# A change to a kernel

A Trainium2 kernel in raw Bass. Each change is traced through the code before it is run; then its result is given, and at the end why.

## The inputs

From the reference program:

~~~python
kernel_name = 'mk_seq_preln_d2_jaxref_r8_6b8b0d'
~~~

The reference program's inputs, by name, type and shape:

~~~text
L0_attn_x: float32 [4, 512, 128]
L0_attn_Wd_q_w: float32 [128, 64]
L0_attn_Wd_q_b: float32 [64]
L0_attn_Wu_q_w: float32 [64, 128]
L0_attn_Wu_q_b: float32 [128]
L0_attn_Wq_r_w: float32 [64, 128]
L0_attn_Wq_r_b: float32 [128]
L0_attn_Wk_r_w: float32 [128, 128]
L0_attn_Wk_r_b: float32 [128]
L0_attn_Wd_kv_w: float32 [128, 64]
L0_attn_Wd_kv_b: float32 [64]
L0_attn_Wu_k_w: float32 [64, 128]
L0_attn_Wu_k_b: float32 [128]
L0_attn_Wu_v_w: float32 [64, 128]
L0_attn_Wu_v_b: float32 [128]
L0_attn_Wo_w: float32 [128, 128]
L0_attn_Wo_b: float32 [128]
L0_ffn_Wqkv: float32 [6, 128, 3072]
L0_ffn_q_scale: float32 [6, 64]
L0_ffn_k_scale: float32 [6, 64]
L0_ffn_Wo: float32 [6, 1024, 128]
L0_ffn_ln_g: float32 [6, 128]
L0_ffn_ln_b: float32 [6, 128]
L0_ffn_W1: float32 [6, 128, 682]
L0_ffn_b1: float32 [6, 682]
L0_ffn_W2: float32 [6, 341, 128]
L0_ffn_b2: float32 [6, 128]
L1_attn_wq: float32 [128, 128]
L1_attn_bq: float32 [128]
L1_attn_wk: float32 [128, 128]
L1_attn_bk: float32 [128]
L1_attn_wv: float32 [128, 128]
L1_attn_bv: float32 [128]
L1_attn_wo: float32 [128, 128]
L1_attn_bo: float32 [128]
L1_ffn_gate_w: float32 [16, 128]
L1_ffn_w1: float32 [16, 128, 512]
L1_ffn_w2: float32 [16, 512, 128]
~~~

## The kernel

This version passes the check below. Parts that the changes do not touch are left out, as marked.

~~~python
from contextlib import ExitStack
import concourse.bass as bass
from concourse import mybir
import numpy as np
F32 = mybir.dt.float32
BF16 = mybir.dt.bfloat16
U32 = mybir.dt.uint32
I32 = mybir.dt.int32
ALU = mybir.AluOpType
ACT = mybir.ActivationFunctionType
AX = mybir.AxisListType
P = 128
BATCH, SEQ = 4, 512
TILES = SEQ // P
# ... lines 15 to 22 left out
DEPTH, LH, LD, WIN = 6, 16, 64, 32
PAIRS = LH // 2
INNER = LH * LD
FF = int(P * 4 * 2 / 3)
FCH = [(0, 128), (128, 128), (256, FF - 256)]
# ... lines 28 to 32 left out
class Chain:
    def __init__(self, eng, sem, start):
        self.eng, self.sem, self.value = eng, sem, start
    def link(self, ins):
        ins.then_inc(self.sem, 1)
        self.value = self.value + 1
        self.eng.wait_ge(self.sem, self.value)
def build(nc, I, out):
    with ExitStack() as ctx:
        def sb(name, shape, dt=F32):
            return ctx.enter_context(nc.sbuf_tensor(name, shape, dt))
        def sem(name):
            return ctx.enter_context(nc.semaphore(name))
        bank = ctx.enter_context(nc.psum_tensor("bank", [P, 8, 512], F32))
        xT = sb("xT", [P, BATCH, SEQ])
        zT = sb("zT", [P, BATCH, SEQ])
        ident = sb("ident", [P, P])
# ... lines 50 to 58 left out
        maskw = sb("maskw", [P, 2, P], BF16)
        maskr = sb("maskr", [P, 512], BF16)
# ... lines 61 to 72 left out
        bias = sb("bias", [P, 16])
        wqkv = sb("wqkv", [P, 3 * INNER])
        wol = sb("wol", [P, PAIRS, P])
        w1 = sb("w1", [P, 2 * FF])
        w2 = sb("w2", [P, 3, P])
        lb = sb("lb", [P, 10])
        qks = sb("qks", [P, 2, LD])
        rotCl = sb("rotCl", [P, TILES, 2 * LD])
        rotSl = sb("rotSl", [P, TILES, 2 * LD])
        xc = sb("xc", [P, SEQ])
        sqn = sb("sqn", [P, SEQ])
        rstd = sb("rstd", [P, SEQ])
        xn = sb("xn", [P, SEQ])
        tick = sb("tick", [P, 1])
        eps = sb("eps", [P, 1])
        xs = sb("xs", [P, WIN + SEQ])
        xf = sb("xf", [P, SEQ])
        kD = sb("kD", [P, 2, PAIRS, 2, WIN + P])
        qT = sb("qT", [P, 2, PAIRS, P])
        vbuf = sb("vbuf", [P, 4096])
        vD = vbuf[:, :].rearrange("p (w c r d) -> p w c r d", w=4, c=PAIRS, r=2)
        v2 = vbuf[:, :].rearrange("p (b w t) -> p b w t", b=2, w=4)
        big = sb("big", [P, 4, 2048])
        rotA, qn, _, rotB = (big[:, j, :] for j in range(4))
        sq = rotA
        mask_f = big[:, 2, 0:768]
        sc = sb("sc", [P, 4, 1024])
        oTl = sb("oTl", [P, PAIRS, SEQ])
        small = sb("small", [P, 8, 32])
        gates = sb("gates", [P, 3, SEQ])
        hT = sb("hT", [P, 3, SEQ])
# ... lines 104 to 130 left out
        init, zeros_set, settled, masks_set = sem("init"), sem("zeros_set"), sem("settled"), sem("masks_set")
        x_tr, x_in = sem("x_tr"), sem("x_in")
        ln_mean, ln_c, ln_sq, ln_var, ln_r, ln_i, ln_out = (
            sem(n) for n in ("ln_mean", "ln_c", "ln_sq", "ln_var", "ln_r", "ln_i", "ln_out"))
        step_done = sem("step_done")
        a_lat, a_latc, a_q, a_k, a_v, a_vc = (sem(n) for n in ("a_lat", "a_latc", "a_q", "a_k", "a_v", "a_vc"))
        a_qf, a_kf, a_ch, a_rc = sem("a_qf"), sem("a_kf"), sem("a_ch"), sem("a_rc")
        x_sum = sem("x_sum")
# ... lines 139 to 146 stand in the diff
            sem(n) for n in ("l_ra", "l_yq", "l_yk", "l_tr", "l_trc", "l_s", "l_e", "l_p"))
        l_pt, l_ptc, l_pv, l_on, l_ot, l_oc, l_wo, l_res, l_xf, l_fn = (
            sem(n) for n in ("l_pt", "l_ptc", "l_pv", "l_on", "l_ot", "l_oc", "l_wo", "l_res", "l_xf", "l_fn"))
        f_h, f_g, f_hd, f_y = sem("f_h"), sem("f_g"), sem("f_hd"), sem("f_y")
# ... lines 151 to 156 left out
        m_xo, m_fin, m_out = sem("m_xo"), sem("m_fin"), sem("m_out")
        block = ctx.enter_context(nc.Block())
        def settle(eng):
            eng.sem_inc(settled, 1)
        def ln_tensor(pe, k, src, b0, b1):
# ... lines 162 to 174 stand in the diff
            act.wait_ge(ln_var, k + 1)
            act.activation(rstd[:, :], bank[:, b1, :], ACT.Sqrt, bias=eps[:, 0:1]).then_inc(ln_r, 1)
        const_loads = [
            (mean_w[:, :], I["c_mean"]), (ropeC[:, :, :], I["c_ropeC"]), (ropeS[:, :, :], I["c_ropeS"]),
# ... lines 179 to 185 left out
        weight_loads = [
# ... lines 187 to 199 left out
            (bias[:, 12:13], col("L1_attn_bk")), (bias[:, 13:14], col("bk_swapped")),
            (bias[:, 14:15], col("L1_attn_bv")), (bias[:, 15:16], col("L1_attn_bo")),
            (gw[:, :], I["gate_t"]),
        ]
# ... lines 204 to 210 stand in the diff
            sp.dma_start(big[:, 0, :].rearrange("p (a d) -> p a d", d=P), xrows).then_inc(ld_x, 16)
            for dst, src in const_loads + weight_loads:
                sp.dma_start(dst, src).then_inc(ld_c, 16)
            sp.wait_ge(zeros_set, 1)
            for j in range(5):
# ... lines 216 to 228 stand in the diff
                sp.dma_start(w2[:, 0:2, :], I["L0_ffn_W2"][l, 0:256, :].rearrange("(a p) d -> p a d", p=P)).then_inc(ld_f, 16)
                sp.dma_start(w2[0:FCH[2][1], 2, :], I["L0_ffn_W2"][l, 256:FF, :]).then_inc(ld_f, 16)
                for j, name in enumerate(("L0_ffn_ln_g", "L0_ffn_ln_b", "L0_ffn_b2")):
                    sp.dma_start(lb[:, j:j + 1], I[name][l, :].rearrange("(p o) -> p o", o=1)).then_inc(ld_f, 16)
                for j in range(6):
# ... lines 234 to 241 stand in the diff
            for e in range(NE):
                if e >= 2:
                    sp.wait_ge(m_h, e - 1)
                    sp.wait_ge(m_y, e - 1)
                sp.dma_start(ew1[:, e % 2, :], I["L1_ffn_w1"][e]).then_inc(m_w[e % 2], 16)
                sp.dma_start(ew2[:, e % 2, :, :], I["L1_ffn_w2"][e].rearrange("(f p) d -> p f d", p=P)).then_inc(m_w[e % 2], 16)
# ... lines 248 to 254 stand in the diff
            pool.memset(xs[:, 0:WIN + 1], 0.0).then_inc(init, 1)
            pool.memset(xf[:, 0:1], 0.0).then_inc(init, 1)
            pool.memset(kD[:, 0, :, :, :], 0.0).then_inc(init, 1)
            pool.memset(kD[:, 1, :, :, :], 0.0).then_inc(init, 1)
# ... lines 259 to 261 left out
                pool.memset(big[:, 1, :], 0.0).then_inc(a_clr, 1)
                pool.memset(va[:, :, :, AD + 1:], 0.0).then_inc(a_clr, 1)
                pool.memset(va[:, :, :, AD:AD + 1], 1.0).then_inc(a_clr, 1)
# ... lines 265 to 270 stand in the diff
                with pool.Fori(0, BATCH) as b:
# ... lines 272 to 277 stand in the diff
                        h = LD // 2
                        pool.tensor_tensor(r4[:, :, :, 0:h], q4[:, :, :, h:], tab[:, :, :, 0:h], ALU.mult).then_inc(l_rb, 1)
                        pool.tensor_tensor(r4[:, :, :, h:], q4[:, :, :, 0:h], tab[:, :, :, h:], ALU.mult).then_inc(l_rb, 1)
                        pool.wait_ge(l_ra, T + 1)
# ... lines 282 to 307 left out
        def _(pe):
# ... lines 309 to 316 left out
            def attention(a):
                base = ATT1 if a else 0
                with pe.Fori(0, BATCH) as b:
# ... lines 320 to 376 left out
                    for u in range(UNITS):
# ... lines 378 to 384 left out
                        for g in range(4):
                            m = pe.matmul(bank[32 * g:32 * g + AV, 6 + j % 2, :], va[:, kt, HG * g + j, :],
                                          pT[:, u % 2, g, :], start=(kt == 0), stop=(kt == TILES - 1),
                                          tile_position=(0, 32 * g))
# ... lines 389 to 398 left out
                    pe.matmul(bank[:, 5, :], wo[:, a, :], oT, start=True, stop=True).then_inc(a_wo, 1)
            attention(0)
            with pe.Fori(0, BATCH) as b:
# ... lines 402 to 525 stand in the diff
                k = MOE0 + b
                pe.wait_ge(step_done, k + 1)
                ln_tensor(pe, k, xT[:, b, :], 0, 1)
            pe.wait_ge(step_done, MOE0 + BATCH + 1)
# ... lines 530 to 575 left out
        def _(act):
            def attention(a):
                base = ATT1 if a else 0
                with act.Fori(0, BATCH) as b:
# ... lines 580 to 599 left out
                    act.activation(oT, bank[:, 4, :], ACT.Identity,
                                   bias=bias[:, 8 + 6 * a:9 + 6 * a]).then_inc(a_otc, 1)
# ... lines 602 to 605 left out
            act.wait_ge(init, 6)
            attention(0)
            act.wait_ge(m_zero, 5 * 16)
# ... lines 609 to 664 stand in the diff
                ln_scalar(act, MOE0 + b, 1)
            act.wait_ge(m_tk, 1)
            for q in range(4):
                act.activation(xtok[:, 4 * q:4 * q + 4, :], bank[:, 3 + q, :].rearrange("p (a d) -> p a d", d=P), ACT.Copy).then_inc(m_tkc, 1)
# ... lines 669 to 683 left out
        def _(dve):
            NEWTON = 2 + 3 * 3
            def inverse_root(ch, out, s):
                u = small[:, 5, :]
                ch.link(dve.tensor_scalar(s, s, 1e-24, None, ALU.max))
                ch.link(dve.tensor_scalar(out.bitcast(I32), s.bitcast(I32), -0.5, float(0x5F3759DF), ALU.mult, ALU.add))
                for _ in range(3):
                    ch.link(dve.scalar_tensor_tensor(out=u, in0=s, scalar=-0.5, in1=out, op0=ALU.mult, op1=ALU.mult))
                    ch.link(dve.tensor_tensor(u, u, out, ALU.mult))
                    ch.link(dve.scalar_tensor_tensor(out=out, in0=u, scalar=1.5, in1=out, op0=ALU.add, op1=ALU.mult))
            def attention(a):
                base = ATT1 if a else 0
                with dve.Fori(0, BATCH) as b:
# ... lines 697 to 699 left out
                    ch = Chain(dve, a_ch, n * 7)
                    for which in range(2):
# ... lines 702 to 708 left out
                        dst = (qf, kf)[which]
# ... lines 710 to 761 left out
            with dve.Fori(0, BATCH) as b:
                k = SEED + b
                dve.wait_ge(step_done, k + 1)
# ... lines 765 to 772 stand in the diff
                                  qk2.unsqueeze(1).broadcast_to([P, TILES, 2, LD]), ALU.mult).then_inc(l_tab, 1)
                for lo in range(2):
                    o, s = (slice(0, h), slice(h, LD)) if lo == 0 else (slice(h, LD), slice(0, h))
                    dve.tensor_tensor(rotSl[:, :, :].rearrange("p c (a d) -> p c a d", a=2)[:, :, :, o],
                                      rotS[:, :, :].rearrange("p c (a d) -> p c a d", a=2)[:, :, :, o],
# ... lines 778 to 853 stand in the diff
            dve.wait_ge(x_sum, BATCH)
            attention(1)
            with dve.Fori(0, BATCH) as b:
# ... lines 857 to 868 left out
            ch = Chain(dve, m_ch, 0)
# ... lines 870 to 940 left out
    scale = (base[None, :].astype(np.float64) ** power[:, None].astype(np.float64)).astype(f).astype(np.float64)
# ... lines 942 to 990 left out
~~~

## The check

Each version is built for the chip and then run in the instruction-level simulator with its race detector on. The run must end, and the outputs must be finite and agree with the reference within bounds. A version can fail by a data race, a semaphore race, a deadlock, NaN or inf, wrong values, a read of memory that it has not written, or a refusal by the build. The simulator fills memory that was never written with NaN and refuses most reads of bytes that still belong to an earlier tile.

## Change 1, to the kernel above

~~~diff
--- before.py
+++ after.py
@@ -139,8 +139,8 @@
         a_clr, a_s, a_mx, a_t, a_q2, a_st, a_p, a_pv, a_oc, a_ob = (
             sem(n) for n in ("a_clr", "a_s", "a_mx", "a_t", "a_q2", "a_st", "a_p", "a_pv", "a_oc", "a_ob"))
         a_on, a_ot, a_otc, a_wo = sem("a_on"), sem("a_ot"), sem("a_otc"), sem("a_wo")
-        ld_qkv, ld_o, ld_f = sem("ld_qkv"), sem("ld_o"), sem("ld_f")
-        l_chr, l_chs, l_tab, l_kh = sem("l_chr"), sem("l_chs"), sem("l_tab"), sem("l_kh")
+        ld_qkv, ld_f = sem("ld_qkv"), sem("ld_f")
+        l_chr, l_chs, l_tab, l_kh, l_trs = sem("l_chr"), sem("l_chs"), sem("l_tab"), sem("l_kh"), sem("l_trs")
         l_xs, l_qk, l_v, l_sq, l_vc, l_qn, l_rb = (
             sem(n) for n in ("l_xs", "l_qk", "l_v", "l_sq", "l_vc", "l_qn", "l_rb"))
         l_ra, l_yq, l_yk, l_tr, l_trc, l_s, l_e, l_p = (
@@ -162,13 +162,17 @@
             pe.matmul(bank[:, b0, :], mean_w[:, :], src, start=True, stop=True).then_inc(ln_mean, 1)
             pe.wait_ge(ln_sq, k + 1)
             pe.matmul(bank[:, b1, :], mean_w[:, :], sqn[:, :], start=True, stop=True).then_inc(ln_var, 1)
-        def ln_vector(dve, k, src, dst, b0, b1):
+        def ln_centre(dve, k, src, b0):
             dve.wait_ge(ln_mean, k + 1)
             dve.tensor_tensor(xc[:, :], src, bank[:, b0, :], ALU.subtract).then_inc(ln_c, 1)
+        def ln_scale(dve, k, dst):
             dve.wait_ge(ln_r, k + 1)
             dve.reciprocal(sqn[:, :], rstd[:, :]).then_inc(ln_i, 1)
             dve.wait_ge(ln_i, k + 1)
             dve.tensor_tensor(dst, xc[:, :], sqn[:, :], ALU.mult).then_inc(ln_out, 1)
+        def ln_vector(dve, k, src, dst, b0, b1):
+            ln_centre(dve, k, src, b0)
+            ln_scale(dve, k, dst)
         def ln_scalar(act, k, b1):
             act.wait_ge(ln_c, k + 1)
             act.activation(sqn[:, :], xc[:, :], ACT.Square).then_inc(ln_sq, 1)
@@ -204,7 +208,7 @@
         xrows = I["L0_attn_x"].rearrange("a (c p) d -> p (a c) d", p=P)
         LOADED = 16 * (len(const_loads) + len(weight_loads))
         SEED, LAYER0, ATT1, MOE0 = BATCH, 2 * BATCH, (2 + DEPTH) * BATCH, (3 + DEPTH) * BATCH
-        NIT = DEPTH * BATCH
+        LDQ, LDF = 3 * 16, 13 * 16
         @block.sync
         def _(sp):
             sp.dma_start(ident[:, :], I["c_ident"]).then_inc(ld_x, 16)
@@ -216,13 +220,20 @@
                 sp.dma_start(disp[j * 512:(j + 1) * 512, :].rearrange("(p r) d -> p (r d)", r=4),
                              oTl[:, 0, :]).then_inc(m_zero, 16)
             def load_layer(l, first):
-                sp.wait_ge(l_v, l * (4 * TILES * BATCH))
-                settle(sp)
-                sp.wait_ge(l_qk, l * (TILES * BATCH))
-                settle(sp)
+                if not first:
+                    sp.wait_ge(l_v, l * (4 * TILES * BATCH))
+                    settle(sp)
+                    sp.wait_ge(l_qk, l * (TILES * BATCH))
+                    settle(sp)
                 sp.dma_start(wqkv[:, :], I["L0_ffn_Wqkv"][l, :, :]).then_inc(ld_qkv, 16)
-                sp.wait_ge(l_wo, l * BATCH)
-                sp.dma_start(wol[:, :, :], I["L0_ffn_Wo"][l, :, :].rearrange("(a p) d -> p a d", p=P)).then_inc(ld_o, 16)
+                if not first:
+                    sp.wait_ge(l_tab, l * 3)
+                    settle(sp)
+                for j, name in enumerate(("L0_ffn_q_scale", "L0_ffn_k_scale")):
+                    sp.dma_start(qks[:, j, :], I[name][l, :].rearrange("(o d) -> o d", o=1).broadcast_to([P, LD])).then_inc(ld_qkv, 16)
+                if not first:
+                    sp.wait_ge(l_wo, l * BATCH)
+                sp.dma_start(wol[:, :, :], I["L0_ffn_Wo"][l, :, :].rearrange("(a p) d -> p a d", p=P)).then_inc(ld_f, 16)
                 if not first:
                     sp.wait_ge(step_done, l * BATCH + LAYER0 + 1)
                 sp.dma_start(w1[:, :], I["L0_ffn_W1"][l, :, :]).then_inc(ld_f, 16)
@@ -234,8 +245,6 @@
                     c0, n = FCH[j % 3]
                     c0 += FF * (j // 3)
                     sp.dma_start(lb[0:n, 3 + j:4 + j], I["L0_ffn_b1"][l, c0:c0 + n].rearrange("(p o) -> p o", o=1)).then_inc(ld_f, 16)
-                for j, name in enumerate(("L0_ffn_q_scale", "L0_ffn_k_scale")):
-                    sp.dma_start(qks[:, j, :], I[name][l, :].rearrange("(o d) -> o d", o=1).broadcast_to([P, LD])).then_inc(ld_f, 16)
             load_layer(0, True)
             with sp.Fori(1, DEPTH) as l:
                 load_layer(l, False)
@@ -248,7 +257,6 @@
             sp.wait_ge(m_fin, 4)
             sp.dma_start(out.rearrange("a (c p) d -> p (a c) d", p=P), fin).then_inc(m_out, 16)
             sp.wait_ge(m_out, 16)
-        LDF = 14 * 16
         @block.gpsimd
         def _(pool):
             pool.memset(oTl[:, 0, :], 0.0).then_inc(zeros_set, 1)
@@ -265,6 +273,7 @@
             clear()
             pool.wait_ge(step_done, LAYER0 + 1)
             pool.memset(vbuf[:, :], 0.0).then_inc(zeros_set, 1)
+            pool.sem_inc(l_trs, 1)
             with pool.Fori(0, DEPTH) as l:
                 pool.wait_ge(l_tab, l * 3 + 3)
                 settle(pool)
@@ -272,6 +281,7 @@
                     for i in range(TILES):
                         T = (l * BATCH + b) * TILES + i
                         pool.wait_ge(l_qn, T + 1)
+                        pool.wait_ge(l_trs, T + 1)
                         q4 = qn.rearrange("p (a h d) -> p a h d", a=2, h=LH)
                         r4 = rotB.rearrange("p (a h d) -> p a h d", a=2, h=LH)
                         tab = rotSl[:, i, :].rearrange("p (a d) -> p a d", a=2).unsqueeze(2).broadcast_to([P, 2, LH, LD])
@@ -402,124 +412,162 @@
                 k = SEED + b
                 pe.wait_ge(step_done, k + 1)
                 ln_tensor(pe, k, xT[:, b, :], 0, 1)
+            def tiles(l, b, tail):
+                it = l * BATCH + b
+                def project_qk(i):
+                    T = it * TILES + i
+                    if i >= 1 or tail:
+                        pe.wait_ge(l_qn, T)
+                    if tail and i == 2:
+                        pe.wait_ge(f_hd, 3 * it - 1)
+                    if tail and i == 3:
+                        pe.wait_ge(f_hd, 3 * it)
+                    for c in range(4):
+                        m = pe.matmul(bank[:, c, :], xs[:, WIN + i * P:WIN + (i + 1) * P],
+                                      wqkv[:, c * 512:(c + 1) * 512], start=True, stop=True)
+                    m.then_inc(l_qk, 1)
+                def project_v(i):
+                    T = it * TILES + i
+                    wv = wqkv[:, 2 * INNER:].rearrange("p (a r d) -> p r a d", r=2, d=LD)
+                    if i >= 1:
+                        pe.wait_ge(l_ptc, T)
+                    for w in range(4):
+                        if w >= 2:
+                            pe.wait_ge(l_vc, 8 * T + 2 * (w - 1))
+                        s = i * P + w * WIN
+                        for r in range(2):
+                            m = pe.matmul(bank[64 * r:64 * r + 64, 6 + w % 2, :], xs[:, s:s + 2 * WIN],
+                                          wv[:, r, :, :], start=True, stop=True)
+                        m.then_inc(l_v, 1)
+                def turn_qk(i):
+                    T = it * TILES + i
+                    if i >= 1:
+                        pe.wait_ge(l_on, T)
+                    elif tail:
+                        pe.wait_ge(ln_r, LAYER0 + it)
+                        pe.wait_ge(ln_c, LAYER0 + it)
+                    pe.wait_ge(l_yq, T + 1)
+                    for c in range(PAIRS):
+                        t = pe.transpose(bank[:, 4 + c // 4, (c % 4) * P:(c % 4 + 1) * P], rotB[:, c * P:(c + 1) * P], ident[:, :])
+                    t.then_inc(l_tr, 1)
+                    if i >= 1:
+                        pe.wait_ge(l_oc, T)
+                    else:
+                        pe.wait_ge(l_vc, 8 * T + 8)
+                    pe.wait_ge(l_yk, T + 1)
+                    for c in range(PAIRS):
+                        t = pe.transpose(bank[:, 6 + c // 4, (c % 4) * P:(c % 4 + 1) * P],
+                                         rotB[:, INNER + c * P:INNER + (c + 1) * P], ident[:, :])
+                    t.then_inc(l_tr, 1)
+                    pe.sem_inc(l_trs, 1)
+                def scores(i):
+                    T = it * TILES + i
+                    pe.wait_ge(l_trc, 3 * T + 1)
+                    settle(pe)
+                    for a in range(2):
+                        pe.matmul(bank[:, 4 + a, :], maskw[:, min(i, 1), :], maskr[:, :], start=True, stop=False,
+                                  skip_group_check=True)
+                    pe.wait_ge(l_trc, 3 * T + 3)
+                    if i >= 1:
+                        pe.wait_ge(l_kh, it * (TILES - 1) + i)
+                    settle(pe)
+                    for c in range(PAIRS):
+                        for w in range(4):
+                            m = pe.matmul(bank[32 * w:32 * w + 32, 4 + c // 4, (c % 4) * P:(c % 4 + 1) * P],
+                                          qT[:, i % 2, c, w * WIN:(w + 1) * WIN],
+                                          kD[:, i % 2, c, :, w * WIN:(w + 2) * WIN], start=False, stop=True,
+                                          tile_position=(0, 32 * w), skip_group_check=True)
+                    m.then_inc(l_s, 1)
+                def turn_p(i):
+                    T = it * TILES + i
+                    pe.wait_ge(l_p, T + 1)
+                    for c in range(PAIRS):
+                        t = pe.transpose(bank[:, 6 + c // 4, (c % 4) * P:(c % 4 + 1) * P], sc[:, 1, c * P:(c + 1) * P], ident[:, :])
+                    t.then_inc(l_pt, 1)
+                def weigh(i):
+                    T = it * TILES + i
+                    pe.wait_ge(l_vc, 8 * T + 8)
+                    pe.wait_ge(l_ptc, T + 1)
+                    pe.wait_ge(l_e, T + 1)
+                    settle(pe)
+                    for c in range(PAIRS):
+                        for w in range(4):
+                            m = pe.matmul(bank[32 * w:32 * w + 32, 4 + c // 4, (c % 4) * P:(c % 4 + 1) * P],
+                                          sc[:, 3, c * P + w * WIN:c * P + (w + 1) * WIN], vD[:, w, c, :, :],
+                                          start=True, stop=True, tile_position=(0, 32 * w))
+                    m.then_inc(l_pv, 1)
+                def turn_o(i):
+                    T = it * TILES + i
+                    pe.wait_ge(l_on, T + 1)
+                    if i + 1 < TILES:
+                        pe.wait_ge(l_vc, 8 * T + 16)
+                    else:
+                        pe.wait_ge(l_ptc, T + 1)
+                    for c in range(PAIRS):
+                        t = pe.transpose(bank[:, 6 + c // 4, (c % 4) * P:(c % 4 + 1) * P], sc[:, 2, c * P:(c + 1) * P], ident[:, :])
+                    t.then_inc(l_ot, 1)
+                pe.wait_ge(l_xs, 2 * it + 2)
+                if tail:
+                    pe.wait_ge(step_done, LAYER0 + it)
+                project_qk(0)
+                if tail:
+                    project_out(it - 1)
+                project_v(0)
+                if tail:
+                    ln_tensor(pe, LAYER0 + it - 1, xf[:, :], 5, 4)
+                project_qk(1)
+                for i in range(TILES):
+                    turn_qk(i)
+                    scores(i)
+                    if tail and i < 3:
+                        pe.wait_ge(l_qn, it * TILES + i + 2)
+                        (ffn_in, ffn_in_last, ffn_out)[i](it - 1)
+                    turn_p(i)
+                    weigh(i)
+                    if i + 2 < TILES:
+                        project_qk(i + 2)
+                    if i + 1 < TILES:
+                        project_v(i + 1)
+                    turn_o(i)
+            def project_out(it):
+                pe.wait_ge(l_oc, (it + 1) * TILES)
+                for c in range(PAIRS):
+                    m = pe.matmul(bank[:, 4, :], wol[:, c, :], oTl[:, c, :], start=(c == 0), stop=(c == PAIRS - 1))
+                m.then_inc(l_wo, 1)
+                pe.wait_ge(l_xf, 2 * it + 2)
+            def ffn_in(it):
+                pe.wait_ge(l_fn, it + 1)
+                for j in range(2):
+                    c0, n = FCH[j]
+                    pe.matmul(bank[0:n, 2 * j, :], w1[:, FF + c0:FF + c0 + n], xn[:, :], start=True, stop=True).then_inc(f_h, 1)
+                    pe.matmul(bank[0:n, 2 * j + 1, :], w1[:, c0:c0 + n], xn[:, :], start=True, stop=True).then_inc(f_h, 1)
+            def ffn_in_last(it):
+                c0, n = FCH[2]
+                pe.wait_ge(f_hd, 3 * it + 1)
+                pe.matmul(bank[0:n, 0, :], w1[:, FF + c0:FF + c0 + n], xn[:, :], start=True, stop=True).then_inc(f_h, 1)
+                pe.matmul(bank[0:n, 1, :], w1[:, c0:c0 + n], xn[:, :], start=True, stop=True).then_inc(f_h, 1)
+            def ffn_out(it):
+                for j in range(3):
+                    pe.wait_ge(f_hd, 3 * it + max(j, 1) + 1)
+                    n = FCH[j][1]
+                    m = pe.matmul(bank[:, 2, :], w2[0:n, j, :], hT[0:n, j, :], start=(j == 0), stop=(j == 2))
+                m.then_inc(f_y, 1)
             with pe.Fori(0, DEPTH) as l:
-                pe.wait_ge(ld_qkv, l * 16 + 16)
-                pe.wait_ge(ld_o, l * 16 + 16)
+                pe.wait_ge(ld_qkv, l * LDQ + LDQ)
+                pe.wait_ge(zeros_set, 2)
+                pe.wait_ge(step_done, l * BATCH + LAYER0 + 1)
+                settle(pe)
+                tiles(l, 0, False)
                 pe.wait_ge(ld_f, l * LDF + LDF)
-                pe.wait_ge(zeros_set, 2)
                 settle(pe)
-                with pe.Fori(0, BATCH) as b:
-                    it = l * BATCH + b
-                    k = LAYER0 + it
-                    pe.wait_ge(step_done, k + 1)
-                    pe.wait_ge(l_xs, 2 * it + 2)
-                    def project_qk(i):
-                        T = it * TILES + i
-                        if i >= 1:
-                            pe.wait_ge(l_trc, 3 * T)
-                        for c in range(4):
-                            m = pe.matmul(bank[:, c, :], xs[:, WIN + i * P:WIN + (i + 1) * P],
-                                          wqkv[:, c * 512:(c + 1) * 512], start=True, stop=True)
-                        m.then_inc(l_qk, 1)
-                    def project_v(i):
-                        T = it * TILES + i
-                        wv = wqkv[:, 2 * INNER:].rearrange("p (a r d) -> p r a d", r=2, d=LD)
-                        if i >= 1:
-                            pe.wait_ge(l_ptc, T)
-                        for w in range(4):
-                            if w >= 2:
-                                pe.wait_ge(l_vc, 8 * T + 2 * (w - 1))
-                            s = i * P + w * WIN
-                            for r in range(2):
-                                m = pe.matmul(bank[64 * r:64 * r + 64, 4 + w % 2, :], xs[:, s:s + 2 * WIN],
-                                              wv[:, r, :, :], start=True, stop=True)
-                            m.then_inc(l_v, 1)
-                    def turn_qk(i):
-                        T = it * TILES + i
-                        pe.wait_ge(l_yq, T + 1)
-                        for c in range(PAIRS):
-                            pe.transpose(bank[:, c // 4, (c % 4) * P:(c % 4 + 1) * P], rotB[:, c * P:(c + 1) * P], ident[:, :])
-                        pe.wait_ge(l_yk, T + 1)
-                        for c in range(PAIRS):
-                            t = pe.transpose(bank[:, 2 + c // 4, (c % 4) * P:(c % 4 + 1) * P],
-                                             rotB[:, INNER + c * P:INNER + (c + 1) * P], ident[:, :])
-                        t.then_inc(l_tr, 1)
-                    def scores(i):
-                        T = it * TILES + i
-                        if i >= 1:
-                            pe.wait_ge(l_on, T)
-                        for a in range(2):
-                            pe.matmul(bank[:, 6 + a, :], maskw[:, min(i, 1), :], maskr[:, :], start=True, stop=False,
-                                      skip_group_check=True)
-                        pe.wait_ge(l_trc, 3 * T + 3)
-                        if i >= 1:
-                            pe.wait_ge(l_kh, it * (TILES - 1) + i)
-                        settle(pe)
-                        for c in range(PAIRS):
-                            for w in range(4):
-                                m = pe.matmul(bank[32 * w:32 * w + 32, 6 + c // 4, (c % 4) * P:(c % 4 + 1) * P],
-                                              qT[:, i % 2, c, w * WIN:(w + 1) * WIN],
-                                              kD[:, i % 2, c, :, w * WIN:(w + 2) * WIN], start=False, stop=True,
-                                              tile_position=(0, 32 * w), skip_group_check=True)
-                        m.then_inc(l_s, 1)
-                    def turn_p(i):
-                        T = it * TILES + i
-                        pe.wait_ge(l_p, T + 1)
-                        pe.wait_ge(l_vc, 8 * T + 8)
-                        if i >= 1:
-                            pe.wait_ge(l_oc, T)
-                        for c in range(PAIRS):
-                            t = pe.transpose(bank[:, 4 + c // 4, (c % 4) * P:(c % 4 + 1) * P], sc[:, 1, c * P:(c + 1) * P], ident[:, :])
-                        t.then_inc(l_pt, 1)
-                    def weigh(i):
-                        T = it * TILES + i
-                        pe.wait_ge(l_ptc, T + 1)
-                        pe.wait_ge(l_e, T + 1)
-                        settle(pe)
-                        for c in range(PAIRS):
-                            for w in range(4):
-                                m = pe.matmul(bank[32 * w:32 * w + 32, 6 + c // 4, (c % 4) * P:(c % 4 + 1) * P],
-                                              sc[:, 3, c * P + w * WIN:c * P + (w + 1) * WIN], vD[:, w, c, :, :],
-                                              start=True, stop=True, tile_position=(0, 32 * w))
-                        m.then_inc(l_pv, 1)
-                    def turn_o(i):
-                        T = it * TILES + i
-                        pe.wait_ge(l_on, T + 1)
-                        if i + 1 < TILES:
-                            pe.wait_ge(l_vc, 8 * T + 16)
-                        for c in range(PAIRS):
-                            t = pe.transpose(bank[:, 4 + c // 4, (c % 4) * P:(c % 4 + 1) * P], sc[:, 2, c * P:(c + 1) * P], ident[:, :])
-                        t.then_inc(l_ot, 1)
-                    project_qk(0)
-                    project_v(0)
-                    for i in range(TILES):
-                        turn_qk(i)
-                        scores(i)
-                        if i + 1 < TILES:
-                            project_qk(i + 1)
-                        turn_p(i)
-                        weigh(i)
-                        if i + 1 < TILES:
-                            project_v(i + 1)
-                        turn_o(i)
-                    pe.wait_ge(l_oc, (it + 1) * TILES)
-                    for c in range(PAIRS):
-                        m = pe.matmul(bank[:, 6, :], wol[:, c, :], oTl[:, c, :], start=(c == 0), stop=(c == PAIRS - 1))
-                    m.then_inc(l_wo, 1)
-                    pe.wait_ge(l_xf, 2 * it + 2)
-                    ln_tensor(pe, k, xf[:, :], 7, 4)
-                    pe.wait_ge(l_fn, it + 1)
-                    for j in range(3):
-                        c0, n = FCH[j]
-                        if j == 2:
-                            pe.wait_ge(f_hd, 3 * it + 1)
-                        pe.matmul(bank[0:n, 4 + 2 * (j % 2), :], w1[:, FF + c0:FF + c0 + n], xn[:, :], start=True, stop=True).then_inc(f_h, 1)
-                        pe.matmul(bank[0:n, 5 + 2 * (j % 2), :], w1[:, c0:c0 + n], xn[:, :], start=True, stop=True).then_inc(f_h, 1)
-                    for j in range(3):
-                        pe.wait_ge(f_hd, 3 * it + max(j, 1) + 1)
-                        n = FCH[j][1]
-                        m = pe.matmul(bank[:, 6, :], w2[0:n, j, :], hT[0:n, j, :], start=(j == 0), stop=(j == 2))
-                    m.then_inc(f_y, 1)
+                with pe.Fori(1, BATCH) as b:
+                    tiles(l, b, True)
+                last = l * BATCH + BATCH - 1
+                project_out(last)
+                ln_tensor(pe, LAYER0 + last, xf[:, :], 5, 4)
+                ffn_in(last)
+                ffn_in_last(last)
+                ffn_out(last)
             pe.wait_ge(x_sum, BATCH)
             attention(1)
             with pe.Fori(0, BATCH) as b:
@@ -609,56 +657,82 @@
             with act.Fori(0, BATCH) as b:
                 act.wait_ge(step_done, SEED + b + 1)
                 ln_scalar(act, SEED + b, 1)
+            def tiles(l, b, tail):
+                it = l * BATCH + b
+                if tail:
+                    act.wait_ge(l_v, 4 * TILES * it)
+                    settle(act)
+                act.activation(xs[0:64, WIN:], zT[0:64, b, :], ACT.Copy).then_inc(l_xs, 1)
+                def squares(i):
+                    T = it * TILES + i
+                    if i >= 1 or tail:
+                        act.wait_ge(l_yq, T)
+                        act.wait_ge(l_yk, T)
+                    act.wait_ge(l_qk, T + 1)
+                    act.activation(sq, bank[:, 0:4, :].rearrange("p a t -> p (a t)"), ACT.Square).then_inc(l_sq, 1)
+                def values(i):
+                    T = it * TILES + i
+                    for w in range(4):
+                        act.wait_ge(l_v, 4 * T + w + 1)
+                        for r in range(2):
+                            act.activation(vD[64 * r:64 * r + 64, w, :, r, :],
+                                           bank[64 * r:64 * r + 64, 6 + w % 2, :].rearrange("p (c d) -> p c d", d=LD),
+                                           ACT.Copy).then_inc(l_vc, 1)
+                squares(0)
+                values(0)
+                if tail:
+                    shift_half(it - 1, b - 1)
+                    ln_scalar(act, LAYER0 + it - 1, 4)
+                squares(1)
+                for i in range(TILES):
+                    T = it * TILES + i
+                    act.wait_ge(l_tr, 2 * T + 1)
+                    act.activation(qT[:, i % 2, :, :], bank[:, 4:6, :].rearrange("p a (c t) -> p (a c) t", t=P), ACT.Copy).then_inc(l_trc, 1)
+                    act.wait_ge(l_tr, 2 * T + 2)
+                    settle(act)
+                    for r in range(2):
+                        act.activation(kD[64 * r:64 * r + 64, i % 2, :, r, WIN:],
+                                       bank[64 * r:64 * r + 64, 6:8, :].rearrange("p a (c t) -> p (a c) t", t=P), ACT.Copy).then_inc(l_trc, 1)
+                    act.wait_ge(l_e, T + 1)
+                    act.activation(sc[:, 1, :], sc[:, 0, :], ACT.Exp, scale=8.0).then_inc(l_p, 1)
+                    act.wait_ge(l_pt, T + 1)
+                    act.activation(sc[:, 3, :], bank[:, 6:8, :].rearrange("p a t -> p (a t)"), ACT.Copy).then_inc(l_ptc, 1)
+                    if tail and i == 0:
+                        gate(it - 1, 0)
+                        gate(it - 1, 1)
+                    if tail and i == 1:
+                        gate(it - 1, 2)
+                    if i + 2 < TILES:
+                        squares(i + 2)
+                    if i + 1 < TILES:
+                        act.wait_ge(l_pv, T + 1)
+                        settle(act)
+                        values(i + 1)
+                    act.wait_ge(l_ot, T + 1)
+                    act.activation(oTl[:, :, i * P:(i + 1) * P],
+                                   bank[:, 6:8, :].rearrange("p a (c t) -> p (a c) t", t=P), ACT.Copy).then_inc(l_oc, 1)
+            def shift_half(it, b):
+                act.wait_ge(l_res, it + 1)
+                settle(act)
+                act.activation(xf[0:64, :], zT[0:64, b, :], ACT.Copy).then_inc(l_xf, 1)
+            def gate(it, j):
+                n = FCH[j][1]
+                act.wait_ge(f_h, 6 * it + 2 * j + 1)
+                act.activation(gates[0:n, j, :], bank[0:n, 2 * (j % 2), :], ACT.Gelu, bias=lb[0:n, 6 + j:7 + j]).then_inc(f_g, 1)
             with act.Fori(0, DEPTH) as l:
                 act.wait_ge(zeros_set, 2)
+                act.wait_ge(step_done, l * BATCH + LAYER0 + 1)
+                settle(act)
+                tiles(l, 0, False)
                 act.wait_ge(ld_f, l * LDF + LDF)
-                with act.Fori(0, BATCH) as b:
-                    it = l * BATCH + b
-                    k = LAYER0 + it
-                    act.wait_ge(step_done, k + 1)
-                    act.activation(xs[0:64, WIN:], zT[0:64, b, :], ACT.Copy).then_inc(l_xs, 1)
-                    def squares(i):
-                        T = it * TILES + i
-                        act.wait_ge(l_qk, T + 1)
-                        act.activation(sq, bank[:, 0:4, :].rearrange("p a t -> p (a t)"), ACT.Square).then_inc(l_sq, 1)
-                    def values(i):
-                        T = it * TILES + i
-                        for w in range(4):
-                            act.wait_ge(l_v, 4 * T + w + 1)
-                            for r in range(2):
-                                act.activation(vD[64 * r:64 * r + 64, w, :, r, :],
-                                               bank[64 * r:64 * r + 64, 4 + w % 2, :].rearrange("p (c d) -> p c d", d=LD),
-                                               ACT.Copy).then_inc(l_vc, 1)
-                    squares(0)
-                    values(0)
-                    for i in range(TILES):
-                        T = it * TILES + i
-                        act.wait_ge(l_tr, T + 1)
-                        act.activation(qT[:, i % 2, :, :], bank[:, 0:2, :].rearrange("p a (c t) -> p (a c) t", t=P), ACT.Copy).then_inc(l_trc, 1)
-                        for r in range(2):
-                            act.activation(kD[64 * r:64 * r + 64, i % 2, :, r, WIN:],
-                                           bank[64 * r:64 * r + 64, 2:4, :].rearrange("p a (c t) -> p (a c) t", t=P), ACT.Copy).then_inc(l_trc, 1)
-                        act.wait_ge(l_e, T + 1)
-                        act.activation(sc[:, 1, :], sc[:, 0, :], ACT.Exp, scale=8.0).then_inc(l_p, 1)
-                        if i + 1 < TILES:
-                            squares(i + 1)
-                        act.wait_ge(l_pt, T + 1)
-                        act.activation(sc[:, 3, :], bank[:, 4:6, :].rearrange("p a t -> p (a t)"), ACT.Copy).then_inc(l_ptc, 1)
-                        if i + 1 < TILES:
-                            act.wait_ge(l_pv, T + 1)
-                            settle(act)
-                            values(i + 1)
-                        act.wait_ge(l_ot, T + 1)
-                        act.activation(oTl[:, :, i * P:(i + 1) * P],
-                                       bank[:, 4:6, :].rearrange("p a (c t) -> p (a c) t", t=P), ACT.Copy).then_inc(l_oc, 1)
-                    act.wait_ge(l_res, it + 1)
-                    settle(act)
-                    act.activation(xf[0:64, :], zT[0:64, b, :], ACT.Copy).then_inc(l_xf, 1)
-                    ln_scalar(act, k, 4)
-                    for j in range(3):
-                        n = FCH[j][1]
-                        act.wait_ge(f_h, 6 * it + 2 * j + 1)
-                        act.activation(gates[0:n, j, :], bank[0:n, 4 + 2 * (j % 2), :], ACT.Gelu, bias=lb[0:n, 6 + j:7 + j]).then_inc(f_g, 1)
+                settle(act)
+                with act.Fori(1, BATCH) as b:
+                    tiles(l, b, True)
+                last = l * BATCH + BATCH - 1
+                shift_half(last, BATCH - 1)
+                ln_scalar(act, LAYER0 + last, 4)
+                for j in range(3):
+                    gate(last, j)
             attention(1)
             with act.Fori(0, BATCH) as b:
                 act.wait_ge(step_done, MOE0 + b + 1)
@@ -765,8 +839,107 @@
                 ln_vector(dve, k, xT[:, b, :], zT[:, b, :], 0, 1)
                 dve.wait_ge(ln_out, k + 1)
                 dve.memset(tick[:, :], 0.0).then_inc(step_done, 1)
+            ss, nrm = small[:, 0, :], small[:, 1, :]
+            mx, den, rden = small[:, 2, 0:LH], small[:, 3, 0:LH], small[:, 4, 0:LH]
+            def tiles(l, b, tail):
+                it = l * BATCH + b
+                if tail:
+                    dve.wait_ge(l_v, 4 * TILES * it)
+                    settle(dve)
+                dve.tensor_copy(xs[64:P, WIN + 1:], zT[64:P, b, 0:SEQ - 1]).then_inc(l_xs, 1)
+                def norm(i):
+                    T = it * TILES + i
+                    ch = Chain(dve, l_chr, T * (NEWTON + 1))
+                    dve.wait_ge(l_sq, T + 1)
+                    ch.link(dve.tensor_reduce(ss, sq.rearrange("p (h d) -> p h d", d=LD), AX.X, ALU.add))
+                    inverse_root(ch, nrm, ss)
+                    dve.tensor_tensor(qn.rearrange("p (h d) -> p h d", d=LD),
+                                      bank[:, 0:4, :].rearrange("p a (h d) -> p (a h) d", d=LD),
+                                      nrm.unsqueeze(2).broadcast_to([P, 2 * LH, LD]), ALU.mult).then_inc(l_qn, 1)
+                def rotate_1(i):
+                    T = it * TILES + i
+                    dve.wait_ge(l_qn, T + 1)
+                    dve.tensor_tensor(rotA.rearrange("p (a h d) -> p a h d", a=2, h=LH), qn.rearrange("p (a h d) -> p a h d", a=2, h=LH),
+                                      rotCl[:, i, :].rearrange("p (a d) -> p a d", a=2).unsqueeze(2).broadcast_to([P, 2, LH, LD]),
+                                      ALU.mult).then_inc(l_ra, 1)
+                def rotate_2(i):
+                    T = it * TILES + i
+                    dve.wait_ge(l_ra, T + 1)
+                    dve.wait_ge(l_rb, 2 * T + 2)
+                    dve.tensor_tensor(rotB[:, 0:INNER], rotA[:, 0:INNER], rotB[:, 0:INNER], ALU.add).then_inc(l_yq, 1)
+                def softmax(i):
+                    T = it * TILES + i
+                    ch = Chain(dve, l_chs, T * 3)
+                    dve.wait_ge(l_s, T + 1)
+                    s3 = bank[:, 4:6, :].rearrange("p a (h j) -> p (a h) j", j=64)
+                    ch.link(dve.tensor_reduce(mx, s3, AX.X, ALU.max))
+                    dve.tensor_tensor(sc[:, 0, :].rearrange("p (h j) -> p h j", j=64), s3,
+                                      mx.unsqueeze(2).broadcast_to([P, LH, 64]), ALU.subtract).then_inc(l_e, 1)
+                def sums(i):
+                    T = it * TILES + i
+                    ch = Chain(dve, l_chs, T * 3 + 1)
+                    dve.wait_ge(l_p, T + 1)
+                    ch.link(dve.tensor_reduce(den, sc[:, 1, :].rearrange("p (h j) -> p h j", j=64), AX.X, ALU.add))
+                    ch.link(dve.reciprocal(rden, den))
+                def normalise(i):
+                    T = it * TILES + i
+                    dve.wait_ge(l_pv, T + 1)
+                    dve.tensor_tensor(sc[:, 2, :].rearrange("p (h d) -> p h d", d=LD),
+                                      bank[:, 4:6, :].rearrange("p a (h d) -> p (a h) d", d=LD),
+                                      rden.unsqueeze(2).broadcast_to([P, LH, LD]), ALU.mult).then_inc(l_on, 1)
+                def rotate(i):
+                    norm(i)
+                    if i == 0 and tail:
+                        residual(it - 1, b - 1)
+                    rotate_1(i)
+                rotate(0)
+                if tail:
+                    centre(it - 1)
+                rotate_2(0)
+                if tail:
+                    scale_norm(it - 1)
+                rotate(1)
+                for i in range(TILES):
+                    softmax(i)
+                    sums(i)
+                    if i + 1 < TILES:
+                        rotate_2(i + 1)
+                    normalise(i)
+                    if tail and i == 0:
+                        hidden(it - 1, 0)
+                        hidden(it - 1, 1)
+                    if tail and i == 1:
+                        hidden(it - 1, 2)
+                    if tail and i == 2:
+                        ffn_end(it - 1, b - 1)
+                    if i + 2 < TILES:
+                        rotate(i + 2)
+            def residual(it, b):
+                dve.wait_ge(l_wo, it + 1)
+                dve.tensor_tensor(zT[:, b, :], bank[:, 4, :], zT[:, b, :], ALU.add).then_inc(l_res, 1)
+                dve.wait_ge(l_res, it + 1)
+                settle(dve)
+                dve.tensor_copy(xf[64:P, 1:], zT[64:P, b, 0:SEQ - 1]).then_inc(l_xf, 1)
+                dve.wait_ge(l_xf, 2 * it + 2)
+            def centre(it):
+                ln_centre(dve, LAYER0 + it, xf[:, :], 5)
+            def scale_norm(it):
+                ln_scale(dve, LAYER0 + it, sqn[:, :])
+                dve.wait_ge(ln_out, LAYER0 + it + 1)
+                dve.tensor_scalar(xn[:, :], sqn[:, :], lb[:, 0:1], lb[:, 1:2], ALU.mult, ALU.add).then_inc(l_fn, 1)
+            def hidden(it, j):
+                n = FCH[j][1]
+                dve.wait_ge(f_h, 6 * it + 2 * j + 2)
+                dve.wait_ge(f_g, 3 * it + j + 1)
+                dve.scalar_tensor_tensor(out=hT[0:n, j, :], in0=bank[0:n, 2 * (j % 2) + 1, :], scalar=lb[0:n, 3 + j:4 + j],
+                                         in1=gates[0:n, j, :], op0=ALU.add, op1=ALU.mult).then_inc(f_hd, 1)
+            def ffn_end(it, b):
+                dve.wait_ge(f_y, it + 1)
+                dve.scalar_tensor_tensor(out=zT[:, b, :], in0=bank[:, 2, :], scalar=lb[:, 2:3],
+                                         in1=zT[:, b, :], op0=ALU.add, op1=ALU.add).then_inc(step_done, 1)
             with dve.Fori(0, DEPTH) as l:
-                dve.wait_ge(ld_f, l * LDF + LDF)
+                dve.wait_ge(ld_qkv, l * LDQ + LDQ)
+                dve.wait_ge(step_done, l * BATCH + LAYER0 + 1)
                 h = LD // 2
                 qk2 = qks[:, :, :]
                 dve.tensor_tensor(rotCl[:, :, :].rearrange("p c (a d) -> p c a d", a=2), rotC[:, :, :].rearrange("p c (a d) -> p c a d", a=2),
@@ -778,76 +951,18 @@
                                       qk2[:, :, s].unsqueeze(1).broadcast_to([P, TILES, 2, h]), ALU.mult).then_inc(l_tab, 1)
                 dve.wait_ge(l_tab, l * 3 + 3)
                 settle(dve)
-                with dve.Fori(0, BATCH) as b:
-                    it = l * BATCH + b
-                    k = LAYER0 + it
-                    dve.wait_ge(step_done, k + 1)
-                    dve.tensor_copy(xs[64:P, WIN + 1:], zT[64:P, b, 0:SEQ - 1]).then_inc(l_xs, 1)
-                    ss, nrm = small[:, 0, :], small[:, 1, :]
-                    mx, den, rden = small[:, 2, 0:LH], small[:, 3, 0:LH], small[:, 4, 0:LH]
-                    def rotate_1(i):
-                        T = it * TILES + i
-                        ch = Chain(dve, l_chr, T * (NEWTON + 1))
-                        dve.wait_ge(l_sq, T + 1)
-                        ch.link(dve.tensor_reduce(ss, sq.rearrange("p (h d) -> p h d", d=LD), AX.X, ALU.add))
-                        inverse_root(ch, nrm, ss)
-                        dve.tensor_tensor(qn.rearrange("p (h d) -> p h d", d=LD),
-                                          bank[:, 0:4, :].rearrange("p a (h d) -> p (a h) d", d=LD),
-                                          nrm.unsqueeze(2).broadcast_to([P, 2 * LH, LD]), ALU.mult).then_inc(l_qn, 1)
-                        dve.wait_ge(l_qn, T + 1)
-                        dve.tensor_tensor(rotA.rearrange("p (a h d) -> p a h d", a=2, h=LH), qn.rearrange("p (a h d) -> p a h d", a=2, h=LH),
-                                          rotCl[:, i, :].rearrange("p (a d) -> p a d", a=2).unsqueeze(2).broadcast_to([P, 2, LH, LD]),
-                                          ALU.mult).then_inc(l_ra, 1)
-                    def rotate_2(i):
-                        T = it * TILES + i
-                        dve.wait_ge(l_ra, T + 1)
-                        dve.wait_ge(l_rb, 2 * T + 2)
-                        dve.tensor_tensor(rotB[:, 0:INNER], rotA[:, 0:INNER], rotB[:, 0:INNER], ALU.add).then_inc(l_yq, 1)
-                    def softmax(i):
-                        T = it * TILES + i
-                        ch = Chain(dve, l_chs, T * 3)
-                        dve.wait_ge(l_s, T + 1)
-                        s3 = bank[:, 6:8, :].rearrange("p a (h j) -> p (a h) j", j=64)
-                        ch.link(dve.tensor_reduce(mx, s3, AX.X, ALU.max))
-                        dve.tensor_tensor(sc[:, 0, :].rearrange("p (h j) -> p h j", j=64), s3,
-                                          mx.unsqueeze(2).broadcast_to([P, LH, 64]), ALU.subtract).then_inc(l_e, 1)
-                    def normalise(i):
-                        T = it * TILES + i
-                        ch = Chain(dve, l_chs, T * 3 + 1)
-                        dve.wait_ge(l_p, T + 1)
-                        ch.link(dve.tensor_reduce(den, sc[:, 1, :].rearrange("p (h j) -> p h j", j=64), AX.X, ALU.add))
-                        ch.link(dve.reciprocal(rden, den))
-                        dve.wait_ge(l_pv, T + 1)
-                        dve.tensor_tensor(sc[:, 2, :].rearrange("p (h d) -> p h d", d=LD),
-                                          bank[:, 6:8, :].rearrange("p a (h d) -> p (a h) d", d=LD),
-                                          rden.unsqueeze(2).broadcast_to([P, LH, LD]), ALU.mult).then_inc(l_on, 1)
-                    rotate_1(0)
-                    rotate_2(0)
-                    for i in range(TILES):
-                        softmax(i)
-                        if i + 1 < TILES:
-                            rotate_1(i + 1)
-                        normalise(i)
-                        if i + 1 < TILES:
-                            rotate_2(i + 1)
-                    dve.wait_ge(l_wo, it + 1)
-                    dve.tensor_tensor(zT[:, b, :], bank[:, 6, :], zT[:, b, :], ALU.add).then_inc(l_res, 1)
-                    dve.wait_ge(l_res, it + 1)
-                    settle(dve)
-                    dve.tensor_copy(xf[64:P, 1:], zT[64:P, b, 0:SEQ - 1]).then_inc(l_xf, 1)
-                    dve.wait_ge(l_xf, 2 * it + 2)
-                    ln_vector(dve, k, xf[:, :], sqn[:, :], 7, 4)
-                    dve.wait_ge(ln_out, k + 1)
-                    dve.tensor_scalar(xn[:, :], sqn[:, :], lb[:, 0:1], lb[:, 1:2], ALU.mult, ALU.add).then_inc(l_fn, 1)
-                    for j in range(3):
-                        n = FCH[j][1]
-                        dve.wait_ge(f_h, 6 * it + 2 * j + 2)
-                        dve.wait_ge(f_g, 3 * it + j + 1)
-                        dve.scalar_tensor_tensor(out=hT[0:n, j, :], in0=bank[0:n, 5 + 2 * (j % 2), :], scalar=lb[0:n, 3 + j:4 + j],
-                                                 in1=gates[0:n, j, :], op0=ALU.add, op1=ALU.mult).then_inc(f_hd, 1)
-                    dve.wait_ge(f_y, it + 1)
-                    dve.scalar_tensor_tensor(out=zT[:, b, :], in0=bank[:, 6, :], scalar=lb[:, 2:3],
-                                             in1=zT[:, b, :], op0=ALU.add, op1=ALU.add).then_inc(step_done, 1)
+                tiles(l, 0, False)
+                dve.wait_ge(ld_f, l * LDF + LDF)
+                settle(dve)
+                with dve.Fori(1, BATCH) as b:
+                    tiles(l, b, True)
+                last = l * BATCH + BATCH - 1
+                residual(last, BATCH - 1)
+                centre(last)
+                scale_norm(last)
+                for j in range(3):
+                    hidden(last, j)
+                ffn_end(last, BATCH - 1)
             with dve.Fori(0, BATCH) as b:
                 dve.wait_ge(step_done, ATT1 + 1)
                 dve.tensor_tensor(xT[:, b, :], xT[:, b, :], zT[:, b, :], ALU.add).then_inc(x_sum, 1)
~~~

### Trace

1. Hunks in order.
 - Semaphores: `ld_o` goes and `l_trs` arrives.
 - `ln_vector` is split into `ln_centre` and `ln_scale`.
 - `NIT` goes. `LDQ = 3 * 16` and `LDF = 13 * 16` arrive.
 - SP `load_layer`: the `qks` loads move to `ld_qkv`, the `wol` load moves to `ld_f`, and the waits are skipped when `first`.
 - Pool: `pool.sem_inc(l_trs, 1)` once, and a wait on `l_trs` for each tile before writing `rotB`.
 - PE: a `tiles(l, b, tail)` function. V projections go to banks 6,7, q transposes and scores to 4,5, k, p and o transposes to 6,7, `project_out` to 4, LN to 5 and 4, and FFN to 0-3. The tail of iteration it-1 runs inside iteration it.
 - ACT: the same split, with `shift_half`, `ln_scalar` and `gate` delayed into the next iteration.
 - DVE: the same split, with `residual`, `centre`, `scale_norm`, `hidden` and `ffn_end` delayed. The table build now waits on `ld_qkv` and `step_done`.

2. Load counts. `ld_qkv` gets wqkv plus two qks, 3 DMAs or 48, which equals `LDQ`. `ld_f` gets wol 1, w1 1, w2 2, three lb columns and six b1 pieces: 13 DMAs or 208, which equals `LDF`. Can the layer 1 loads overwrite live data? `wqkv` waits for `l_v` 64 and `l_qk` 16, which are all of layer 0's projections. `qks` waits for `l_tab` 3, and `wol` for `l_wo` 4. `w1`, `w2` and `lb` wait for `step_done` 13, the end of layer 0. Can a layer 1 increment meet a layer 0 wait? The waiters must already have passed for those values to be reached. The loads close.

3. Banks 0-3. In iteration it, `ffn_in` follows `pe.wait_ge(l_qn, it * TILES + i + 2)`, so norm(1) has read its banks. `project_qk(2)` waits for `f_hd` 3it-1, which is 3(it-1)+2, the first two hidden parts. `project_qk(3)` waits for 3it, the third. Bank 2 from `ffn_out` is read by `ffn_end`, and the next iteration's `project_qk(0)` waits for `step_done` LAYER0+it'. With it' = it+1 that is LAYER0+it+1, the end of it-1. These close.

4. Banks 4,5. `turn_qk(0)` with a tail waits for `ln_r` and `ln_c` at LAYER0+it, the LN of it-1. `turn_qk(i)` waits for `l_on` T. The mask matmul waits for `l_trc` 3T+1, the qT copy. `weigh` waits for `l_e` T+1, after the scores were read. Banks 6,7: k transposes wait for `l_vc` 8T+8 at i=0 or `l_oc` T. `turn_p` follows `l_trc` 3T+3 from `scores`. `project_v(i)` waits for `l_ptc` T, and `turn_o` waits for `l_vc` 8T+16 or `l_ptc`. No bank overlap is found.

5. rotA. `squares(1)` writes `sq = rotA` ahead of the loop. Could Pool still be reading rotA's k half for tile 0? `act.wait_ge(l_yk, T)` with T=1 covers that sum, and `l_yq` covers the DVE one. norm(1) then waits for `l_sq` 2. Closed.

6. rotB. norm(1) now runs before `softmax(0)`, so `l_qn` 2 no longer implies that tile 0's transposes have read rotB. The change adds `pe.sem_inc(l_trs, 1)` after `t.then_inc(l_tr, 1)`, and Pool waits for it. No wait for `l_tr` stands between them. The Trainium skill's page on PSUM states that a sequencer-only increment waits only for earlier instructions to be dispatched, not completed. So `l_trs` alone does not keep Pool's `r4` write for tile 1 behind the last k transposes. Without another wait this is a possible race on rotB at it=0. Whether the detector treats this increment as unordered does not follow from the printed lines alone.

7. The first iteration with a tail: l=0, b=1, it=1, T=4. Before it, `l_xf` is 0, because `tiles(0, 0, False)` calls neither `shift_half` nor `residual`. Each engine is walked in turn.
 - PE: waits for `l_xs` 4 and `step_done` LAYER0+1 = 9, both reachable. `project_qk(0)` waits for `l_qn` 4, then `l_qk` becomes 5. Next is `project_out(0)`: it waits for `l_oc` 4, issues 8 matmuls into bank 4, `l_wo` becomes 1, and then its last line `pe.wait_ge(l_xf, 2 * it + 2)` demands `l_xf` 2. Only after that does `project_v(0)` come.
 - ACT: copies into xs, `squares(0)` on `l_qk` 5, then `values(0)`, whose first line is `act.wait_ge(l_v, 4 * T + w + 1)` = 17. `shift_half(it - 1, b - 1)` stands after `values(0)`.
 - DVE: norm(0), then `residual(0, 0)`: `l_wo` 1 is met, `l_res` becomes 1, the copy to `xf[64:P, 1:]` makes `l_xf` 1, and then it waits for `l_xf` 2.

8. Is there another source for the second `l_xf` increment? The printed increments are DVE's in `residual` and ACT's in `shift_half`, and the ACT one needs ACT past `values(0)`. Is there another source for `l_v` 17? Iteration 0 issues 4 tiles times 4 windows = 16, and the 17th is the first window of `project_v(0)` in iteration 1, which PE issues after the `l_xf` wait. So PE waits for ACT's `l_xf`, while ACT waits for PE's `l_v`. DVE waits for the same `l_xf`. Could PE reach `project_v(0)` out of order? The wait stands in PE's own instruction stream before those matmuls, and the only reordering the Trainium skill's TensorE page describes is the pull-ahead of weight loads. The cycle holds on every schedule.

9. Does iteration 0 get that far? PE: `project_qk(0)`, `project_v(0)`, then `project_qk(1)` after `l_qn` 1. ACT: `squares(0)`, `values(0)`, then `squares(1)` after `l_yq` and `l_yk` 1. DVE: rotate(0), rotate_2(0), rotate(1), where norm(1) needs `l_sq` 2. Pool needs `l_trs` 1, met by its own increment. `turn_qk(0)` then raises `l_trs` to 2, which Pool needs for tile 1 and so for `rotate_2(1)`. `squares(2)` needs `l_yq` 2, which comes before `normalise(0)`. ACT then waits for `l_pv` 1 and PE's `weigh(0)` supplies it. No cycle without a tail.

10. Remaining places. The drained tail after the Fori, `project_out(last)` on PE with `shift_half(last, ...)` first on ACT, has no `project_v` between and would be sound, but it is never reached. The `hidden` and `gate` counts agree with `f_h` 6it+2j+1 and 6it+2j+2.

11. Weighing. The PE/ACT cycle over `l_xf` 2 and `l_v` 17 at it=1 is certain on any timing. Any rotB overlap would be met earlier, in iteration 0. The forecast is a hang, with a data race as the alternative.

Verdict before the run: it deadlocks (chance of passing: 2 in 100).

### Result

The version deadlocked.

~~~text
DeadlockException: Deadlock detected!
simulate(): machine quiescent with 23 timeline(s) still parked — deadlock:
  Core 0: ACT waits for PE, PE waits for ACT.
  The program has branches, so an instruction said to be still to come may never run.
  Core 0: ACT is stuck at I-3683 (Activation, kernel.py:678): l_v (Sem151) is 16 and must be >= 17. PE I-1045 (Matmult, kernel.py:439) adds 1 on each pass of its loop, and PE is stuck in that loop at I-1684; 31 more instructions would add to it.
  Core 0: PE is stuck at I-1684 (Matmult, kernel.py:439): l_xf (Sem172) is 1 and must be >= 2. ACT I-3710 (Activation, kernel.py:717) would add 1, but comes 13 instructions after I-3683, where ACT is stuck; 3 more instructions would add to it.
  Core 0: PL is stuck at I-5717 (FusedRegOps, just before kernel.py:293): l_ra (Sem156) is 4 and must be >= 5
~~~

## Trying a fix

Steps 7 and 8 found this: the PE message's `l_xf` 1 of 2 is the last line of `project_out(0)`, and the ACT message's `l_v` 16 of 17 is the first wait of `values(0)` at it=1. The wait must guard only the reads of `xf`, after `project_v(0)`.

~~~diff
--- before.py
+++ after.py
@@ -515,4 +515,5 @@
                 project_v(0)
                 if tail:
+                    pe.wait_ge(l_xf, 2 * it)
                     ln_tensor(pe, LAYER0 + it - 1, xf[:, :], 5, 4)
                 project_qk(1)
@@ -535,5 +536,4 @@
                     m = pe.matmul(bank[:, 4, :], wol[:, c, :], oTl[:, c, :], start=(c == 0), stop=(c == PAIRS - 1))
                 m.then_inc(l_wo, 1)
-                pe.wait_ge(l_xf, 2 * it + 2)
             def ffn_in(it):
                 pe.wait_ge(l_fn, it + 1)
@@ -565,4 +565,5 @@
                 last = l * BATCH + BATCH - 1
                 project_out(last)
+                pe.wait_ge(l_xf, 2 * last + 2)
                 ln_tensor(pe, LAYER0 + last, xf[:, :], 5, 4)
                 ffn_in(last)
~~~

`project_v(0)` now raises `l_v` before PE needs `l_xf`, so ACT reaches `shift_half` and frees PE and DVE. Iteration it-1 needs 2(it-1)+2 = 2it increments. Both reads of `xf` and the overwrite of bank 4 stay guarded, and banks 6,7 are apart. No later cycle is found through the three FFN parts. The open risk is `l_trs` from step 6, whose bare increment may be judged a race, or a fault in tails that have never run. Chance of passing: 66 in 100.

The patched version passed the check.

The run confirms that moving the wait behind `project_v(0)` ends the deadlock and that the delayed tails end with correct outputs; it was not run on a chip. The patch cures the cycle and adds no order. It gives up nothing of the change. DVE's own `l_xf` wait still stands in `residual`, before `rotate_1(0)`, though only `centre` reads `xf` there.

## Why change 1 failed

The deciding rule comes from the code: each engine meets its waits in program order, so two engines lock when each stands at a wait that only an increment behind the other's wait can meet. In the earlier kernel PE's wait for `xf` came after all of an iteration's `project_v` calls, and ACT's `xf` copy after all its `values` calls, so no cycle arose. A chip would hang too, as TensorE's described reordering covers only weight loads.

The trace in hindsight. Step 7 decided it, and step 8 excluded other sources for the two missing increments. The result also supports step 9, since iteration 0 completed. Step 6's doubt holds only for the bare `pe.sem_inc(l_trs, 1)` taken alone. The patched version keeps that line unchanged and passed the check. An increment that follows dispatch and not completion does not by itself order Pool's `rotB` write after the last k transposes. A PE wait for `l_tr` at `2 * T + 2` before that increment would make it order them by itself (not run).

To carry over. When one iteration's tail is woven into the next, walk each engine's stream at the first pass with a tail and check that no wait, whether carried along inside a helper or not, now precedes work that another engine needs before it can make the increment waited for.
